# A change to a kernel

A Trainium2 kernel in raw Bass. Each change is traced through the code before it is run; then its result is given, and at the end why.

## The inputs

The reference program's inputs, by name, type and shape:

~~~text
x: float32 [4, 2048, 512]
ctx_2048: float32 [4, 77, 1024]
mask_BxS2_if0: int32 [4, 77]
L0_xattn_W_in: float32 [512, 512]
L0_xattn_b_in: float32 [512]
L0_xattn_g_res: float32 [512]
L0_xattn_g_init: float32 [1024]
L0_ffn_clip_x: float32 [1]
L0_ffn_clip_down: float32 [1]
L0_ffn_w_gate: float32 [1408, 512]
L0_ffn_w_up: float32 [1408, 512]
L0_ffn_w_down: float32 [512, 1408]
~~~

## The kernel

This version passes the check below. Parts that the changes do not touch are left out, as marked.

~~~python
import math
from contextlib import ExitStack
import numpy as np
import concourse.bass as bass
from concourse import mybir
F32 = mybir.dt.float32
F16 = mybir.dt.float16
BF16 = mybir.dt.bfloat16
I32 = mybir.dt.int32
ALU = mybir.AluOpType
ACT = mybir.ActivationFunctionType
AX = mybir.AxisListType
P = 128
BATCH, SEQ, D = 4, 2048, 512
DG = 1024
NP = 77
INNER = 1408
TILES = BATCH * SEQ // P
GT = 4
GROUPS = TILES // GT
GTOK = GT * P
KC = D // P
IC = INNER // P
PAIRS = GROUPS // 2
PT = 2 * GT
PARTS = ((0, 4), (4, 8), (8, IC))
LN_EPS, RMS_EPS, EPSILON = 1e-5, 1e-5, 1e-3
QMAX = 127.0
MAGIC = 1.5 * 2.0 ** 23
X_UP = 2.0 ** 11
W_TOP = 256.0
HOT = 2.0 ** 15
TAB_TOP = X_UP * W_TOP / HOT
def at_least(eng, sem, value):
    if not isinstance(value, int) or value > 0:
        eng.wait_ge(sem, value)
def build(nc, x_in, ctx_in, lens_in, w_in, b_in, g_res, g_init, clip_x, clip_down, w_gate, w_up, w_down, out):
    x_v = x_in.rearrange("b s d -> (b s) d").rearrange("(g p j) d -> g p (j d)", g=GROUPS, p=P)
    out_v = out.rearrange("b s d -> (b s) d").rearrange("(g p j) d -> g p (j d)", g=GROUPS, p=P)
    h_dram = nc.dram_tensor("h_spill", [GROUPS, P, IC * GTOK], F32).ap()
    es = ExitStack()
    with es:
        def sb(name, shape, dt):
            return es.enter_context(nc.sbuf_tensor(name, shape, dt))
        def sem(name):
            return es.enter_context(nc.semaphore(name))
# ... lines 47 to 52 left out
        work = sb("work", [P, 44032 // 4], F32)
# ... lines 54 to 57 left out
        def view(lo, n_bytes, dt):
            return work[:, lo // 4:(lo + n_bytes) // 4].bitcast(dt)
# ... lines 60 to 77 left out
        def scratch(lo, n_bytes, dt):
            return xs[:, lo // 4:(lo + n_bytes) // 4].bitcast(dt)
        w_raw = scratch(32768, 8192, F32).rearrange("p (c d) -> p c d", c=KC)
        squares = scratch(32768, 4096, F32)[0:NP, :]
        ctx_s = scratch(40960, 16384, F32)[0:NP, :].rearrange("q (b d) -> q b d", b=BATCH)
# ... lines 83 to 100 left out
        def small(name, n, dt=F32):
            return sb(name, [P, n], dt)
# ... lines 103 to 107 left out
        EARLY = TILES - PT
# ... lines 109 to 136 left out
        NAMES = ("wtop", "wtop_all", "inv_m", "w_up", "tab_up", "down", "clipx", "clipd", "sigx", "sigd",
                 "xsq", "xsq_all", "xmax", "xscale", "xinv", "hmax", "hmax_all", "hscale", "hinv", "tmp", "tmp2")
        def s(name, n=1):
            k = NAMES.index(name)
            return sc[:, k:k + n]
        bank = [es.enter_context(nc.psum_tensor(f"bank{i}", [P, 512], F32)) for i in range(8)]
        psT, psO, psSq = bank[0:2], bank[2:4], bank[4:6]
        psG, psU, psX = bank[0:2], bank[2:4], bank[4:6]
        psF = bank[0:2] + bank[6:8]
        (clips_loaded, cols_loaded, rows_loaded, lens_loaded, gcol_loaded, ctx_loaded, win_loaded, id_made, tri_made, lmat_made,
         pool_step, dve_step, act_step, w_turned, w_taken, lens_ready, ends_done, ctx_var, ctx_std, ctx_normed,
         dep_done, dep_taken, dep_ready, ge_ready, counted, cnt_taken, hot_done, clips_exp, to_reduce, reduced, w_scale_ready,
         whi_done, tabhi_done, tablo_done, sdrow_done, sdrow_taken, scratch_free) = [sem(n) for n in (
            "clips_loaded cols_loaded rows_loaded lens_loaded gcol_loaded ctx_loaded win_loaded id_made tri_made lmat_made "
            "pool_step dve_step act_step w_turned w_taken lens_ready ends_done ctx_var ctx_std ctx_normed "
            "dep_done dep_taken dep_ready ge_ready counted cnt_taken hot_done clips_exp to_reduce reduced w_scale_ready "
            "whi_done tabhi_done tablo_done sdrow_done sdrow_taken scratch_free").split()]
        (gu_loaded, gu_max_done, gu_inv_ready, gu_shifted, gu_nat_ready, gu_turned, dn_loaded, dn_max_done,
         dn_scale_done, dn_inv_ready, gu_scale_done, dn_shifted, dn_nat_ready, dn_turned) = [
            sem(n) for n in (
                "gu_loaded gu_max_done gu_inv_ready gu_shifted gu_nat_ready gu_turned dn_loaded dn_max_done "
                "dn_scale_done dn_inv_ready gu_scale_done dn_shifted dn_nat_ready dn_turned").split()]
        weights_taken = [sem("weights_taken6"), sem("weights_taken7")]
        x_loaded = [sem("x_loaded_even"), sem("x_loaded_odd")]
        (stats_done, aggr_done, var_ready, std_ready, rr_done, norm_ready, xn_done, turned, hi_done, lo_done,
         mm_done, x2_done, mean_done, sq_done, max_done) = [sem(n) for n in (
            "stats_done aggr_done var_ready std_ready rr_done norm_ready xn_done turned hi_done lo_done "
            "mm_done x2_done mean_done sq_done max_done").split()]
        (xvar_ready, xstd_done, first_ready, first_scaled, first_rounded, first_done, xinv_ready, sgu_ready,
         xmax_ready, xroot_done, xscale_ready, v_done, rnd_done, xq_done, xq_turned,
         xqT_done, gate_done, up_done, silu_done, h_done, hmax_done, hrun_done, hscale_ready) = [sem(n) for n in (
            "xvar_ready xstd_done first_ready first_scaled first_rounded first_done xinv_ready sgu_ready "
            "xmax_ready xroot_done xscale_ready v_done rnd_done xq_done xq_turned "
            "xqT_done gate_done up_done silu_done h_done hmax_done hrun_done hscale_ready").split()]
        h_stored = [sem(f"h_stored{p}") for p in range(3)]
        h_loaded = [[sem(f"h_loaded{b}{p}") for p in range(3)] for b in range(2)]
        (hs_first, hr_first, hq_first, hs_done, hr_done, hq_done, part_used, y_summed, y_scaled, y_added,
         y_added_dve) = [sem(n) for n in (
            "hs_first hr_first hq_first hs_done hr_done hq_done part_used y_summed y_scaled y_added "
            "y_added_dve").split()]
        stored = [sem("stored_even"), sem("stored_odd")]
        block = es.enter_context(nc.Block())
        class At:
            def __init__(self, i):
                self.i = i
                self.static = isinstance(i, int)
            def tile(self, off):
                return PT * self.i + off
            def group(self, off):
                return 2 * self.i + off
            def chunk(self, off):
                return 2 * IC * self.i + off
            def col(self, off):
                t = self.tile(off)
                return slice(t, t + 1) if self.static else bass.ds(t, 1)
            def batch(self, off):
                return self.tile(off) // (SEQ // P)
            def loads(self, n):
                return self.i + (n + 1) // 2
            def has(self, off, unit, total):
                return not self.static or 0 <= unit * self.i + off < total
        def gu_chunks(at):
            return 2 if not at.static else max(0, min(2, IC - 2 * at.i))
        def gu_before(at):
            return 2 if not at.static else (gu_chunks(At(at.i - 1)) if at.i else 0)
        def gu_count(at):
            return 4 * at.i if not at.static else min(4 * at.i, 2 * IC)
        def has_dn(at):
            return not at.static or at.i < KC
        def dn_before(at):
            return not at.static or 1 <= at.i <= KC
        def weight_pairs(eng, body):
            body(At(0))
            with eng.Fori(1, KC) as i:
                body(At(i))
            for i in range(KC, PAIRS):
                body(At(i))
        CHUNKS = SEQ // 512
        PIECES = [(b, c) for b in range(BATCH) for c in (*range(CHUNKS), "recurrence")]
        for b, place in ((1, 11), (BATCH - 1, 15)):
            PIECES.remove((b, "recurrence"))
            PIECES.insert(place, (b, "recurrence"))
        FIRST = CHUNKS + 1
        def pieces_of(m):
            return PIECES[FIRST + 2 * m:FIRST + 2 * m + 2]
        def by_dve(at, off, j):
            if not at.static or at.group(off) < GROUPS - 2:
                return False
            return at.group(off) == GROUPS - 1 or j >= 2
        def pieces_h(at, h, p):
            c0, c1 = PARTS[p]
            if at.static and at.group(h) == 0 and p == 0:
                return (0, 1), (1, 2), (2, c1)
            return ((c0, c1),)
        def pairs(eng, body):
            body(At(0))
            with eng.Fori(1, PAIRS - 1) as i:
                body(At(i))
            body(At(PAIRS - 1))
        @block.sync
        def _(sp):
# ... lines 238 to 241 left out
            def load_x(at, h):
                at_least(sp, x_loaded[h], 16 * at.i)
                sp.dma_start(xs[:, bass.ds(at.group(h) * (GT * D), GT * D)],
                             x_v[at.group(h), :, :]).then_inc(x_loaded[h], 16)
# ... lines 246 to 249 left out
            def load_pair(at):
                n = gu_chunks(at)
                if n:
                    at_least(sp, gu_nat_ready, gu_count(at))
                    for w in range(2):
                        rows = w_gu[w][bass.ds(2 * at.i, n), :, :].rearrange("c p d -> p c d")
                        sp.dma_start(raw_gu[:, w * n:(w + 1) * n, :], rows).then_inc(gu_loaded, 16)
                if at.static and at.i == 6:
                    sp.wait_ge(gu_nat_ready, 2 * IC)
                load_x(At(at.i + 1), 0)
                if has_dn(at):
                    at_least(sp, dn_nat_ready, at.i)
                    sp.dma_start(raw_dn, w_dn[at.i, :, :]).then_inc(dn_loaded, 16)
                if at.static and at.i == 5:
                    sp.wait_ge(dn_nat_ready, KC)
                if at.static and at.i == 6:
# ... lines 266 to 268 left out
            load_pair(At(0))
            sp.wait_ge(scratch_free, 1)
            with sp.Fori(1, KC) as i:
                load_pair(At(i))
            for i in range(KC, PAIRS - 1):
                load_pair(At(i))
            def store_h(at):
                for h in range(2):
                    if at.static and at.group(h) == GROUPS - 1:
                        continue
                    for p, (c0, c1) in enumerate(PARTS):
                        sp.wait_ge(h_done, at.chunk(IC * h + c1))
                        sp.dma_start(h_dram[at.group(h), :, c0 * GTOK:c1 * GTOK],
                                     h2[:, c0:c1, :].rearrange("p c n -> p (c n)")).then_inc(h_stored[p], 16)
            pairs(sp, store_h)
            def load_h(group, b):
                for p, (c0, c1) in enumerate(PARTS):
                    yield lambda p=p, c0=c0, c1=c1: sp.dma_start(
                        hin[b][:, c0:c1, :].rearrange("p c n -> p (c n)"),
                        h_dram[group, :, c0 * GTOK:c1 * GTOK]).then_inc(h_loaded[b][p], 16)
# ... lines 289 to 293 left out
            def step(at):
                for h in range(2):
                    if at.has(h + 2, 2, GROUPS):
                        for p, go in enumerate(load_h(at.group(h + 1), h)):
                            sp.wait_ge(hr_done, 3 * at.group(h) + p + 1)
                            go()
                    if at.has(h - 1, 2, GROUPS):
                        store_out(at, h - 1)
            def store_out(at, off):
                if by_dve(at, off, GT - 1):
                    sp.wait_ge(y_added, 4 * GROUPS - 6)
                    sp.wait_ge(y_added_dve, 2)
                else:
                    sp.wait_ge(y_added, 4 * at.group(off) + 4)
                group = GROUPS - 1 if at.static and at.group(off) == 0 else at.group(off - 1)
                sp.dma_start(out_v[group, :, :], xs[:, bass.ds(group * (GT * D), GT * D)]).then_inc(
                    stored[off % 2], 16)
# ... lines 311 to 320 left out
        def _(pool):
# ... lines 322 to 350 left out
            def reduce(n, one, every):
                pool.wait_ge(to_reduce, n)
                nc.gpsimd.partition_all_reduce(s(every), s(one), P, bass.bass_isa.ReduceOp.max).then_inc(reduced, 1)
            reduce(1, "wtop", "wtop_all")
            def integers(at):
                for u in range(2 * gu_chunks(at)):
                    pool.wait_ge(gu_shifted, gu_count(at) + u + 1)
                    if u == 0:
                        at_least(pool, gu_turned, 2 * at.i)
                    nc.gpsimd.tensor_tensor(nat_gu[:, u, :], raw_gu[:, u, :], magic[:, 0:1].to_broadcast([P, D]),
                                            ALU.subtract).then_inc(gu_nat_ready, 1)
                if has_dn(at):
                    pool.wait_ge(dn_shifted, at.i + 1)
                    at_least(pool, dn_turned, 2 * at.i)
                    nc.gpsimd.tensor_tensor(nat_dn, raw_dn, magic[:, 0:1].to_broadcast([P, INNER]), ALU.subtract
                                            ).then_inc(dn_nat_ready, 1)
# ... lines 367 to 369 left out
            def add_y(at):
                for m in range(PT):
                    if by_dve(at, m // GT, m % GT):
                        continue
                    t = TILES - GT + m if at.static and at.group(m // GT) == 0 else at.tile(m - GT)
                    pool.wait_ge(y_scaled, at.tile(m + 1))
                    nc.gpsimd.tensor_tensor(x2[:, t, :], x2[:, t, :], ys[:, m % GT, :], ALU.add).then_inc(y_added, 1)
            pairs(pool, add_y)
        @block.tensor
        def _(pe):
# ... lines 380 to 387 left out
            for k in range(KC):
# ... lines 389 to 391 left out
                last.then_inc(w_turned, 1)
            def piece(b, c):
                n = PIECES.index((b, c))
                ps = bank[6 + n % 2][0:NP, :]
                if n >= 2:
                    b2, c2 = PIECES[n - 2]
                    if c2 == "recurrence":
                        pe.wait_ge(dep_taken, b2 + 1)
                    else:
                        pe.wait_ge(cnt_taken, CHUNKS * b2 + c2 + 1)
                if c == "recurrence":
                    pe.wait_ge(ctx_normed, min(b, 1) + 1)
                    nc.tensor.matmul(ps, lmat_r[:, b, :], ctx_s[:, b, 0:D], start=True, stop=True).then_inc(dep_done, 1)
                else:
                    if c == 0:
                        pe.wait_ge(ge_ready, b + 1)
                    nc.tensor.matmul(ps, ones16, ge[:, b % 2, c * 512:(c + 1) * 512], start=True, stop=True
                                     ).then_inc(counted, 1)
            for c in range(CHUNKS):
                piece(0, c)
            def turn(at, off):
                pe.wait_ge(xn_done, at.tile(off + 1))
                at_least(pe, lo_done, at.tile(off - 1))
                for k in range(KC):
                    last = nc.tensor.transpose(psT[off % 2][:, k * P:(k + 1) * P],
                                               xn[:, off % 2, k * P:(k + 1) * P], id32[:, :])
                last.then_inc(turned, 1)
            def product(at, off):
                z = off % 2
                ps = psO[z][:, :]
                pe.wait_ge(hi_done, at.tile(off + 1))
                at_least(pe, x2_done, at.tile(off - 1))
                for k in range(KC):
                    nc.tensor.matmul(ps, hiT[:, z, k, :], whi[:, k, :], start=(k == 0), stop=False)
                    nc.tensor.matmul(ps, hiT[:, z, k, :], wlo[:, k, :], start=False, stop=False)
                if at.static and at.i == 0 and off == 0:
                    pe.wait_ge(tablo_done, 1)
                one_hot = hot[:, at.group(off // GT), :, off % GT]
                b = at.batch(off)
                nc.tensor.matmul(ps, one_hot, tabhi[:, b, :], start=False, stop=False)
                nc.tensor.matmul(ps, one_hot, tablo[:, b, :], start=False, stop=False)
                pe.wait_ge(lo_done, at.tile(off + 1))
                for k in range(KC):
                    last = nc.tensor.matmul(ps, loT[:, z, k, :], whi[:, k, :], start=False, stop=(k == KC - 1))
                last.then_inc(mm_done, 1)
            def turn_gu(at):
                n = gu_before(at)
                pe.wait_ge(cnt_taken, CHUNKS * BATCH)
                pe.wait_ge(gu_nat_ready, gu_count(at))
                for w in range(2):
                    ps = bank[6 + w][:, :].bitcast(BF16).rearrange("p (c k i) -> p c k i", c=2, k=KC)
                    for c in range(n):
                        for k in range(KC):
                            last = nc.tensor.transpose(ps[:, c, k, :], nat_gu[:, w * n + c, k * P:(k + 1) * P],
                                                       id16[:, :])
                    last.then_inc(gu_turned, 1)
            def turn_dn(at, z):
                if z == 0:
                    pe.wait_ge(dn_nat_ready, at.i)
                pe.wait_ge(weights_taken[z], 2 * at.i - 1)
                ps = bank[6 + z][:, :].bitcast(BF16).rearrange("p (c e) -> p c e", e=P)
                for c in range(8 * z, min(8 * z + 8, IC)):
                    last = nc.tensor.transpose(ps[:, c - 8 * z, :], nat_dn[:, c * P:(c + 1) * P], id16[:, :])
                last.then_inc(dn_turned, 1)
            def phase1(at):
                for m in range(PT):
                    if m == 1 and gu_before(at):
                        turn_gu(at)
                    if m == 3 and dn_before(at):
                        turn_dn(at, 0)
                        turn_dn(at, 1)
                    if at.has(m + 1, PT, TILES):
                        turn(at, m + 1)
                    if at.static and at.i == 0:
                        for b, c in pieces_of(m):
                            piece(b, c)
                    product(at, m)
            pe.wait_ge(w_taken, KC)
            turn(At(0), 0)
            piece(0, "recurrence")
            weight_pairs(pe, phase1)
            pe.wait_ge(lo_done, TILES)
            for z in range(2):
                pe.wait_ge(weights_taken[z], (IC + 1) // 2 + KC)
            for j in range(GT):
                pe.wait_ge(xn_done, TILES + j + 1)
                for k in range(KC):
                    last = nc.tensor.transpose(psF[k][:, j * P:(j + 1) * P], xn[:, j % 2, k * P:(k + 1) * P], id32[:, :])
                last.then_inc(turned, 1)
            def turn_xq(at, goff, jj):
                n = 2 * at.group(goff - 1) + jj
                pe.wait_ge(xq_done, n + 1)
                at_least(pe, xqT_done, n - 1)
                ps = psX[jj][:, :].bitcast(BF16).rearrange("p (j k n) -> p j k n", j=2, k=KC)
                for j in range(2):
                    for k in range(KC):
                        last = nc.tensor.transpose(ps[:, j, k, :], xq[:, 2 * jj + j, k * P:(k + 1) * P], id16[:, :])
                last.then_inc(xq_turned, 1)
            def phase2(at):
                for h in range(2):
                    first = at.static and at.group(h) == 0
                    if not first:
                        pe.wait_ge(xqT_done, 2 * at.group(h - 1) + 2)
# ... lines 495 to 511 left out
            for c in range(KC):
                k = 2 * IC + c
                last = nc.tensor.matmul(bank[4][:, c * P:(c + 1) * P], wscale[:, k:k + 1].to_broadcast([P, P]),
                                        id32[:, :], start=True, stop=True)
            last.then_inc(sdrow_done, 1)
            def phase3(at):
                for h in range(2):
                    if at.static and at.i == 0 and h == 1:
                        pe.wait_ge(sdrow_taken, 1)
                    at_least(pe, y_scaled, at.tile(GT * (h - 1)))
                    for p, (c0, c1) in enumerate(PARTS):
# ... lines 523 to 533 left out
                        if p < 2:
                            last.then_inc(part_used, 1)
            pairs(pe, phase3)
        @block.scalar
        def _(act):
            with nc.allow_non_contiguous_dma(reason="a few hundred numbers"):
                act.dma_start(gi_col[:, :], g_init[0:D].rearrange("(k p) -> p k", p=P)).then_inc(cols_loaded, 16)
                act.dma_start(b_col[:, :], b_in.rearrange("(k p) -> p k", p=P)).then_inc(cols_loaded, 16)
            act.dma_start(s("clipx"), clip_x.rearrange("(o d) -> o d", o=1).to_broadcast([P, 1])).then_inc(clips_loaded, 16)
            act.dma_start(ctx_s, ctx_in.rearrange("b q d -> q b d")).then_inc(ctx_loaded, 16)
            act.dma_start(s("clipd"), clip_down.rearrange("(o d) -> o d", o=1).to_broadcast([P, 1])).then_inc(
                clips_loaded, 16)
            act.dma_start(gi_row, g_init[0:D].rearrange("(o d) -> o d", o=1).to_broadcast([NP, D])).then_inc(
                rows_loaded, 16)
            act.dma_start(b_row, b_in.rearrange("(o d) -> o d", o=1).to_broadcast([NP, D])).then_inc(rows_loaded, 16)
            def square_ctx(b):
                if b:
                    act.wait_ge(act_step, b)
                nc.scalar.activation(squares, ctx_s[:, b, :], ACT.Square,
                                     accum_out=css[0:NP, b:b + 1]).then_inc(act_step, 1)
            def root_ctx(b0, b1):
                act.wait_ge(ctx_var, b0 + 1 if b0 == 0 else 2)
                nc.scalar.activation(css[0:NP, BATCH + b0:BATCH + b1], css[0:NP, BATCH + b0:BATCH + b1], ACT.Sqrt
                                     ).then_inc(ctx_std, 1)
            def count(b, c):
                act.wait_ge(counted, CHUNKS * b + c + 1)
                if b >= 2 and c == 0:
                    act.wait_ge(hot_done, b - 1)
                nc.scalar.activation(cnt[:, b % 2, c * 512:(c + 1) * 512], bank[6 + PIECES.index((b, c)) % 2][0:NP, :],
                                     ACT.Relu, bias=minus_one[0:NP, :]).then_inc(cnt_taken, 1)
            def high_tab(b):
                act.wait_ge(dep_ready, b + 1)
                nc.scalar.activation(tabhi[:, b, :], dep[:, b, :], ACT.Copy, scale=s("tab_up")[0:NP, :]
                                     ).then_inc(tabhi_done, 1)
            def normalise(at, off):
                if off % GT == 0:
                    act.wait_ge(norm_ready, at.group(off // GT) + 1)
                at_least(act, turned, at.tile(off - 1))
                z, g = off % 2, off // GT % 2
                c = GT * g + off % GT
                nc.scalar.activation(xn[:, z, :], x2[:, at.tile(off), :], ACT.Identity, scale=rr[:, c:c + 1],
                                     bias=nm[:, c:c + 1]).then_inc(xn_done, 1)
            def high(at, off):
                act.wait_ge(turned, at.tile(off + 1))
                at_least(act, mm_done, at.tile(off - 1))
                z = off % 2
                nc.scalar.copy(hiT[:, z].rearrange("p k n -> p (k n)"), psT[z][:, :]).then_inc(hi_done, 1)
            def squares2(at, off):
                act.wait_ge(mean_done, at.tile(off + 1))
                at_least(act, max_done, at.tile(off - 1))
                t = at.tile(off)
                nc.scalar.activation(psSq[off % 2][:, :], x2[:, t, :], ACT.Square, bias=nm2[:, at.col(off)],
                                     accum_out=ssq[:, at.col(off)]).then_inc(sq_done, 1)
            def root(at, goff):
                z = goff % 2
                act.wait_ge(var_ready, at.group(goff) + 1)
                nc.scalar.activation(vv[:, GT * z:GT * z + GT], vv[:, GT * z:GT * z + GT], ACT.Sqrt
                                     ).then_inc(std_ready, 1)
            def shift_gu(at, u):
                if u == 0:
                    act.wait_ge(gu_inv_ready, at.i + 1)
                nc.scalar.activation(raw_gu[:, u, :], raw_gu[:, u, :], ACT.Identity, scale=winv[:, u:u + 1],
                                     bias=magic[:, 0:1]).then_inc(gu_shifted, 1)
            def shift_dn(at):
                act.wait_ge(dn_inv_ready, at.i + 1)
                nc.scalar.activation(raw_dn, raw_dn, ACT.Identity, scale=winv[:, 4:5], bias=magic[:, 0:1]
                                     ).then_inc(dn_shifted, 1)
            def take_gu(at, w):
                n = gu_before(at)
                act.wait_ge(gu_turned, 2 * at.i - 1 + w)
                ps = bank[6 + w][:, :].bitcast(BF16).rearrange("p (c k i) -> p k c i", c=2, k=KC)
                to = wguT[:, w, :, bass.ds((at.i - 1) * (2 * P), n * P)].rearrange("p k (c i) -> p k c i", c=n)
                nc.scalar.copy(to, ps[:, :, 0:n, :]).then_inc(weights_taken[w], 1)
            def take_dn(at, z):
                act.wait_ge(dn_turned, 2 * at.i - 1 + z)
                ps = bank[6 + z][:, :].bitcast(BF16).rearrange("p (c e) -> p c e", e=P)
                c0, c1 = 8 * z, min(8 * z + 8, IC)
                nc.scalar.copy(wdT[:, c0:c1, bass.ds((at.i - 1) * P, P)], ps[:, 0:c1 - c0, :]).then_inc(weights_taken[z], 1)
            def phase1(at):
                for m in range(PT):
                    if at.has(m + 1, PT, TILES):
                        high(at, m + 1)
                    if m % GT == 1 and at.has(m // GT + 1, 2, GROUPS):
                        root(at, m // GT + 1)
                    if at.has(m + 2, PT, TILES):
                        normalise(at, m + 2)
                    if m in (1, 2) and gu_before(at):
                        take_gu(at, m - 1)
# ... lines 622 to 626 left out
                    if m == 7 and has_dn(at):
                        shift_dn(at)
                    if at.static and at.i == 0:
                        setup_part(m)
                    if at.static and at.i == PAIRS - 1:
                        if m == 3:
                            act.wait_ge(xvar_ready, 1)
# ... lines 634 to 638 left out
            def normalise_first(j):
                if j == 0:
                    act.wait_ge(first_ready, 1)
                act.wait_ge(turned, TILES + j - 1)
                nc.scalar.activation(xn[:, j % 2, :], x2[:, j, :], ACT.Identity, scale=r2[:, j:j + 1],
                                     bias=bq[:, j:j + 1]).then_inc(xn_done, 1)
            def setup_part(m):
                for b, c in pieces_of(m):
                    if c != "recurrence":
                        count(b, c)
                if m == 0:
                    for b in range(1, BATCH):
                        square_ctx(b)
                if m == 1:
                    root_ctx(1, BATCH)
                for b, when in ((1, 4), (2, 5), (3, 6)):
                    if m == when:
                        high_tab(b)
            for c in range(CHUNKS):
                count(0, c)
            act.wait_ge(clips_loaded, 32)
            nc.scalar.activation(s("sigx", 2), s("clipx", 2), ACT.Exp, scale=-1.0).then_inc(clips_exp, 1)
            root(At(0), 0)
            act.wait_ge(ctx_loaded, 16)
            act.wait_ge(w_turned, KC)
            square_ctx(0)
            normalise(At(0), 0)
            root_ctx(0, 1)
            act.wait_ge(w_scale_ready, 1)
            for k in range(KC):
                nc.scalar.activation(whi[:, k, :], wp[:, k, :], ACT.Copy, scale=s("w_up")).then_inc(whi_done, 1)
            normalise(At(0), 1)
            high(At(0), 0)
            high_tab(0)
            weight_pairs(act, phase1)
            squares2(At(PAIRS), -2)
            squares2(At(PAIRS), -1)
            act.wait_ge(xvar_ready, 2)
            nc.scalar.activation(r2[:, EARLY:], t64[:, EARLY:], ACT.Sqrt).then_inc(xstd_done, 1)
            normalise_first(2)
            normalise_first(3)
            act.wait_ge(xmax_ready, 1)
            nc.scalar.activation(s("xmax"), s("xsq_all"), ACT.Sqrt).then_inc(xroot_done, 1)
# ... lines 682 to 689 left out
            def scale_x(at, goff, j):
                if at.static and at.group(goff) == 1 and j == 0:
                    act.wait_ge(first_rounded, KC)
                    act.wait_ge(xscale_ready, 1)
                at_least(act, rnd_done, 2 * at.group(goff - 1) + j // 2)
                off = GT * goff + j
                nc.scalar.activation(v2[:, j % 2, :], x2[:, at.tile(off), :], ACT.Identity, scale=r2[:, at.col(off)],
                                     bias=bq[:, at.col(off)]).then_inc(v_done, 1)
            def take_xqT(at, goff, jj):
                act.wait_ge(xq_turned, 2 * at.group(goff - 1) + jj + 1)
                ps = psX[jj][:, :].bitcast(BF16).rearrange("p (j k n) -> p j k n", j=2, k=KC)
                to = xqT[:, goff % 2, :, 2 * jj * P:2 * (jj + 1) * P].rearrange("p k (j n) -> p j k n", j=2)
                nc.scalar.copy(to, ps).then_inc(xqT_done, 1)
# ... lines 703 to 717 left out
            def scale_h(at, h):
                for p, (c0, c1) in enumerate(PARTS):
                    if h % 2 or not (at.static and at.group(h) == 0):
                        act.wait_ge(h_loaded[h % 2][p], 16 * at.loads(h))
                    for lo, hi in pieces_h(at, h, p):
                        part = hin[h % 2][:, lo:hi, :].rearrange("p c n -> p (c n)")
                        nc.scalar.activation(part, part, ACT.Identity, scale=s("hinv"), bias=magic[:, 0:1]
                                             ).then_inc(hs_first if hi < c1 else hs_done, 1)
            def phase3(at):
                for h in range(2):
                    if at.has(h + 1, 2, GROUPS):
                        scale_h(at, h + 1)
# ... lines 730 to 732 left out
        def _(dve):
            steps = [0]
            def link(ins):
                steps[0] += 1
                ins.then_inc(dve_step, 1)
                dve.wait_ge(dve_step, steps[0])
# ... lines 739 to 757 left out
            def reached(b):
                if b >= 2:
                    dve.wait_ge(counted, CHUNKS * (b - 1))
                nc.vector.tensor_scalar(ge[:, b % 2, :], iota_t, pos[:, b:b + 1], first[0:NP, b:b + 1],
                                        ALU.is_ge, ALU.mult).then_inc(ge_ready, 1)
# ... lines 763 to 779 left out
            nc.vector.tensor_scalar(s("wtop"), s("wtop"), 1e-30, None, ALU.max).then_inc(to_reduce, 1)
            def var_ctx(b0, b1):
                dve.wait_ge(act_step, b1)
                nc.vector.tensor_scalar(css[0:NP, BATCH + b0:BATCH + b1], css[0:NP, b0:b1], 1.0 / DG, RMS_EPS,
                                        ALU.mult, ALU.add).then_inc(ctx_var, 1)
            def norm_ctx(b0, b1):
                dve.wait_ge(ctx_std, min(b0, 1) + 1)
                dve.wait_ge(lmat_made, 3)
                link(nc.vector.reciprocal(css[0:NP, 2 * BATCH + b0:2 * BATCH + b1], css[0:NP, BATCH + b0:BATCH + b1]))
                for b in range(b0, b1):
                    k = 2 * BATCH + b
                    last = nc.vector.tensor_scalar(lmat_r[:, b, :], lmat, css[0:NP, k:k + 1], None, ALU.mult)
                last.then_inc(ctx_normed, 1)
            def one_hot(b):
                dve.wait_ge(cnt_taken, CHUNKS * (b + 1))
                nc.vector.tensor_scalar(hot_b[:, b, :], cnt[:, b % 2, :], pcol[0:NP, :], HOT,
                                        ALU.is_equal, ALU.mult).then_inc(hot_done, 1)
            def table(b):
                dve.wait_ge(dep_done, b + 1)
                if b == 0:
                    dve.wait_ge(rows_loaded, 32)
                nc.vector.tensor_tensor(dep[:, b, :], bank[6 + PIECES.index((b, "recurrence")) % 2][0:NP, :], gi_row,
                                        ALU.mult).then_inc(dep_taken, 1)
                dve.wait_ge(dep_taken, b + 1)
                nc.vector.tensor_tensor(dep[:, b, :], dep[:, b, :], b_row, ALU.add).then_inc(dep_ready, 1)
            def low_tab(b):
                dve.wait_ge(tabhi_done, b + 1)
                nc.vector.scalar_tensor_tensor(tablo[:, b, :], dep[:, b, :], s("tab_up")[0:NP, :], tabhi[:, b, :],
                                               ALU.mult, ALU.subtract).then_inc(tablo_done, 1)
            def bn(at, off):
                if off % GT == 0:
                    dve.wait_ge(x_loaded[off // GT % 2], 16 * at.loads(off // GT + 1))
                nc.vector.bn_stats(stv[:, off // GT % 2, off % GT, :], x2[:, at.tile(off), :]).then_inc(stats_done, 1)
            def gather(at, goff):
                z = goff % 2
                for j in range(GT):
                    nc.vector.bn_aggr(mvv[:, z, j, :], stv[:, z, j, :]).then_inc(aggr_done, 1)
                dve.wait_ge(aggr_done, at.tile(GT * goff + GT))
                nc.vector.tensor_scalar(vv[:, GT * z:GT * z + GT], mvv[:, z, :, 1], (1.0 + RMS_EPS) / X_UP ** 2,
                                        LN_EPS * RMS_EPS / X_UP ** 2, ALU.mult, ALU.add).then_inc(var_ready, 1)
            def inverse(at, goff):
                z = goff % 2
                c = slice(GT * z, GT * z + GT)
                dve.wait_ge(std_ready, at.group(goff) + 1)
                nc.vector.reciprocal(rr[:, c], vv[:, c]).then_inc(rr_done, 1)
                dve.wait_ge(rr_done, at.group(goff) + 1)
                nc.vector.scalar_tensor_tensor(nm[:, c], mvv[:, z, :, 0], -1.0, rr[:, c], ALU.mult, ALU.mult
                                               ).then_inc(norm_ready, 1)
            def low_part(at, off):
                z = off % 2
                dve.wait_ge(hi_done, at.tile(off + 1))
                at_least(dve, mm_done, at.tile(off - 1))
                nc.vector.tensor_tensor(loT[:, z].rearrange("p k n -> p (k n)"), psT[z][:, :],
                                        hiT[:, z].rearrange("p k n -> p (k n)"), ALU.subtract).then_inc(lo_done, 1)
            def residual(at, off):
                dve.wait_ge(mm_done, at.tile(off + 1))
                t = at.tile(off)
                nc.vector.scalar_tensor_tensor(x2[:, t, :], psO[off % 2][:, :], s("down"), x2[:, t, :], ALU.mult,
                                               ALU.add, accum_out=sum2[:, off % PT:off % PT + 1]).then_inc(x2_done, 1)
            def mean(at, off):
                dve.wait_ge(x2_done, at.tile(off + 1))
                nc.vector.tensor_scalar(nm2[:, at.col(off)], sum2[:, off % PT:off % PT + 1], -1.0 / D, None, ALU.mult
                                        ).then_inc(mean_done, 1)
            def largest(at, off):
                dve.wait_ge(sq_done, at.tile(off + 1))
                nc.vector.tensor_reduce(msq[:, at.col(off)], psSq[off % 2][:, :], AX.X, ALU.max).then_inc(max_done, 1)
            def max_dn(at):
                dve.wait_ge(dn_loaded, 16 * at.i + 16)
                nc.vector.tensor_reduce(wmax[:, 4:5], raw_dn, AX.X, ALU.max, apply_absolute_value=True
                                        ).then_inc(dn_max_done, 1)
            def scale_dn(at):
                dve.wait_ge(dn_max_done, at.i + 1)
                k = 2 * IC + at.i
                col = slice(k, k + 1) if at.static else bass.ds(k, 1)
                nc.vector.tensor_scalar(wmax[:, 4:5], wmax[:, 4:5], 1.0 / QMAX, None, ALU.mult).then_inc(dn_scale_done, 1)
                dve.wait_ge(dn_scale_done, at.i + 1)
                at_least(dve, dn_shifted, at.i)
                nc.vector.reciprocal(winv[:, 4:5], wmax[:, 4:5]).then_inc(dn_inv_ready, 1)
                nc.vector.tensor_copy(wscale[:, col], wmax[:, 4:5])
            def max_gu(at, u):
                if u == 0:
                    dve.wait_ge(gu_loaded, 32 * at.i + 32)
                nc.vector.tensor_reduce(wmax[:, u:u + 1], raw_gu[:, u, :], AX.X, ALU.max, apply_absolute_value=True
                                        ).then_inc(gu_max_done, 1)
            def scale_gu(at):
                n = gu_chunks(at)
                dve.wait_ge(gu_max_done, gu_count(at) + 2 * n)
                nc.vector.tensor_scalar(wmax[:, 0:2 * n], wmax[:, 0:2 * n], 1.0 / QMAX, None, ALU.mult
                                        ).then_inc(gu_scale_done, 1)
                dve.wait_ge(gu_scale_done, at.i + 1)
                at_least(dve, gu_shifted, gu_count(at))
                nc.vector.reciprocal(winv[:, 0:2 * n], wmax[:, 0:2 * n]).then_inc(gu_inv_ready, 1)
                nc.vector.tensor_copy(wsc[:, :, bass.ds(2 * at.i, n)],
                                      wmax[:, 0:2 * n].rearrange("p (w c) -> p w c", w=2))
            def phase1(at):
                for m in range(PT):
# ... lines 876 to 887 left out
                    if m % GT == 0 and group_next:
                        dve.wait_ge(stats_done, at.tile(GT * goff + GT))
# ... lines 890 to 902 left out
                    if m == 6 and has_dn(at):
                        scale_dn(at)
                    if at.static and at.i == 0:
                        setup_part(m)
                    if at.static and at.i == PAIRS - 1 and m == 2:
                        dve.wait_ge(sq_done, EARLY)
                        nc.vector.tensor_scalar(t64[:, 0:EARLY], ssq[:, 0:EARLY], 1.0 / D, LN_EPS, ALU.mult, ALU.add
                                                ).then_inc(xvar_ready, 1)
                    if at.static and at.i == PAIRS - 1 and m == 4:
                        early_norms()
            def newton(root, square, tmp):
                link(nc.vector.reciprocal(tmp, root))
                link(nc.vector.tensor_tensor(tmp, tmp, square, ALU.mult))
                link(nc.vector.tensor_tensor(tmp, tmp, root, ALU.add))
                link(nc.vector.tensor_scalar(root, tmp, 0.5, None, ALU.mult))
            def early_norms():
                e = slice(0, EARLY)
                dve.wait_ge(max_done, EARLY)
                link(nc.vector.reciprocal(tmp64[:, e], t64[:, e]))
                link(nc.vector.tensor_tensor(tmp64[:, e], tmp64[:, e], msq[:, e], ALU.mult))
                link(nc.vector.tensor_reduce(xpart[:, 0:1], tmp64[:, e], AX.X, ALU.max))
                dve.wait_ge(xstd_done, 1)
                newton(r2[:, e], t64[:, e], tmp64[:, e])
                link(nc.vector.reciprocal(r2[:, e], r2[:, e]))
                nc.vector.tensor_tensor(bq[:, 0:GT], nm2[:, 0:GT], r2[:, 0:GT], ALU.mult).then_inc(first_ready, 1)
            def setup_part(m):
                if m == 0:
                    reached(2)
                if m == 1:
                    var_ctx(1, BATCH)
                if m == 2:
                    norm_ctx(1, BATCH)
                    one_hot(1)
                    reached(3)
                if m == 3:
                    table(1)
                if m == 4:
                    low_tab(1)
                    table(2)
                if m == 5:
                    one_hot(2)
                    low_tab(2)
                    table(3)
                if m == 6:
                    low_tab(3)
                if m == 7:
                    one_hot(3)
                    dve.wait_ge(clips_exp, 1)
                    link(nc.vector.tensor_scalar(s("sigx", 2), s("sigx", 2), 1.0, None, ALU.add))
                    link(nc.vector.reciprocal(s("sigx", 2), s("sigx", 2)))
                    nc.vector.tensor_scalar(s("sigx", 2), s("sigx", 2), 1.0 / QMAX, None, ALU.mult).then_inc(
                        scratch_free, 1)
            for j in range(GT):
                bn(At(0), j)
            dve.wait_ge(stats_done, GT)
            gather(At(0), 0)
            dve.wait_ge(reduced, 1)
            link(nc.vector.reciprocal(s("inv_m"), s("wtop_all")))
            nc.vector.tensor_scalar(s("w_up"), s("inv_m"), W_TOP, None, ALU.mult).then_inc(w_scale_ready, 1)
            nc.vector.tensor_scalar(s("down"), s("wtop_all"), 1.0 / (X_UP * W_TOP), None, ALU.mult)
            nc.vector.tensor_scalar(s("tab_up"), s("inv_m"), TAB_TOP, None, ALU.mult).then_inc(w_scale_ready, 1)
            inverse(At(0), 0)
            one_hot(0)
            var_ctx(0, 1)
            norm_ctx(0, 1)
            dve.wait_ge(w_scale_ready, 2)
            for k in range(KC):
                dve.wait_ge(whi_done, k + 1)
                nc.vector.scalar_tensor_tensor(wlo[:, k, :], wp[:, k, :], s("w_up"), whi[:, k, :], ALU.mult,
                                               ALU.subtract)
            table(0)
            low_part(At(0), 0)
            reached(1)
            low_tab(0)
            bn(At(0), GT)
            bn(At(0), GT + 1)
            weight_pairs(dve, phase1)
            end = At(PAIRS)
            residual(end, -1)
            mean(end, -1)
            largest(end, -3)
            largest(end, -2)
            late = slice(EARLY, TILES)
# ... lines 986 to 1006 left out
            for k in range(KC):
                dve.wait_ge(first_scaled, k + 1)
                nc.vector.tensor_scalar(xqT[:, 0, k, :], v2[:, k % 2, :], MAGIC, QMAX, ALU.subtract, ALU.min
                                        ).then_inc(first_rounded, 1)
                dve.wait_ge(first_rounded, k + 1)
                nc.vector.tensor_scalar(xqT[:, 0, k, :], xqT[:, 0, k, :], -QMAX - 1.0, None, ALU.max
                                        ).then_inc(first_done, 1)
            def round_x(at, goff, jj):
                n = 2 * at.group(goff - 1) + jj
                dve.wait_ge(v_done, 2 * n + 2)
                at_least(dve, xq_turned, n - 1)
                part = xq[:, 2 * jj:2 * jj + 2, :]
                nc.vector.tensor_scalar(part, v2, MAGIC, MAGIC, ALU.add, ALU.subtract).then_inc(rnd_done, 1)
                dve.wait_ge(rnd_done, n + 1)
                nc.vector.tensor_scalar(part, part, QMAX, -QMAX - 1.0, ALU.min, ALU.max).then_inc(xq_done, 1)
            def largest_h(at, n):
                dve.wait_ge(h_done, at.chunk(n + 1))
                nc.vector.tensor_reduce(hm[:, n:n + 1], h2[:, n % IC, :], AX.X, ALU.max, apply_absolute_value=True
                                        ).then_inc(hmax_done, 1)
# ... lines 1026 to 1049 left out
            def round_h(at, h):
                for p, (c0, c1) in enumerate(PARTS):
# ... lines 1052 to 1054 left out
                    else:
                        at_least(dve, y_summed, at.tile(GT * h))
# ... lines 1057 to 1071 left out
            def scale_y(at, off):
                for j in range(GT):
                    dve.wait_ge(y_summed, at.tile(GT * off + j + 1))
                    if by_dve(at, off - 1, j):
                        dve.wait_ge(y_added_dve, j - 1)
                    else:
                        at_least(dve, y_added, at.tile(GT * (off - 1) + j + 1))
                    nc.vector.scalar_tensor_tensor(ys[:, j, :], bank[4 * (off % 2) + j][:, :], s("hscale"),
                                                   sdrow, ALU.mult, ALU.mult).then_inc(y_scaled, 1)
                    if by_dve(at, off, j):
                        dve.wait_ge(y_scaled, at.tile(GT * off + j + 1))
                        t = TILES - 2 * GT + j + (0 if at.group(off) == GROUPS - 1 else -GT)
                        nc.vector.tensor_tensor(x2[:, t, :], x2[:, t, :], ys[:, j, :], ALU.add).then_inc(y_added_dve, 1)
            def phase3(at):
                for h in range(2):
                    if at.has(h - 1, 2, GROUPS):
                        scale_y(at, h - 1)
                    if at.has(h + 1, 2, GROUPS):
                        round_h(at, h + 1)
            round_h(At(0), 0)
            dve.wait_ge(sdrow_done, 1)
            nc.vector.tensor_copy(sdrow, bank[4][:, :]).then_inc(sdrow_taken, 1)
            pairs(dve, phase3)
            scale_y(At(PAIRS), -1)
INPUTS = ("x", "ctx_2048", "mask_BxS2_if0", "L0_xattn_W_in", "L0_xattn_b_in", "L0_xattn_g_res", "L0_xattn_g_init",
          "L0_ffn_clip_x", "L0_ffn_clip_down", "L0_ffn_w_gate", "L0_ffn_w_up", "L0_ffn_w_down")
def kernel(**inputs):
# ... lines 1099 to 1104 left out
    for name in INPUTS:
        a = np.ascontiguousarray(inputs[name])
        arrays[name] = a
        args.append(nc.dram_tensor(name, a.shape, mybir.dt.from_np(a.dtype), kind="ExternalInput").ap())
    out = nc.dram_tensor("out", (BATCH, SEQ, D), mybir.dt.float32, kind="ExternalOutput").ap()
# ... lines 1110 to 1113 left out
~~~

## The check

Each version is built for the chip and then run in the instruction-level simulator with its race detector on. The run must end, and the outputs must be finite and agree with the reference within bounds. A version can fail by a data race, a semaphore race, a deadlock, NaN or inf, wrong values, a read of memory that it has not written, or a refusal by the build. The simulator fills memory that was never written with NaN and refuses most reads of bytes that still belong to an earlier tile. The race detector takes semaphore waits and drains, with what follows from them, as order. Queue order serves between TensorE's matmuls and transposes, except in the row-tile case below; on another engine it does not order a compute instruction's write after an earlier compute instruction's read, whatever the distance. It also counts as data races, when nothing orders them, two engines on one PSUM bank and 32-partition quadrant, reads included; two matmuls from different row tiles of one tiling mode into one bank and quadrant; and two Pool instructions in which different Q7 cores both read or both write the same 16 partitions, the cores being counted from each operand's start partition. A wait on an engine's compute instruction covers its earlier compute instructions. Most reads of SBUF or PSUM bytes last written under another tensor's name are refused, padding included.

## Change 1, to the kernel above

~~~diff
--- before.py
+++ after.py
@@ -146,11 +146,11 @@
         (clips_loaded, cols_loaded, rows_loaded, lens_loaded, gcol_loaded, ctx_loaded, win_loaded, id_made, tri_made, lmat_made,
          pool_step, dve_step, act_step, w_turned, w_taken, lens_ready, ends_done, ctx_var, ctx_std, ctx_normed,
          dep_done, dep_taken, dep_ready, ge_ready, counted, cnt_taken, hot_done, clips_exp, to_reduce, reduced, w_scale_ready,
-         whi_done, tabhi_done, tablo_done, sdrow_done, sdrow_taken, scratch_free) = [sem(n) for n in (
+         whi_done, wlo_done, tabhi_done, tablo_done, sdrow_done, sdrow_taken, scratch_free) = [sem(n) for n in (
             "clips_loaded cols_loaded rows_loaded lens_loaded gcol_loaded ctx_loaded win_loaded id_made tri_made lmat_made "
             "pool_step dve_step act_step w_turned w_taken lens_ready ends_done ctx_var ctx_std ctx_normed "
             "dep_done dep_taken dep_ready ge_ready counted cnt_taken hot_done clips_exp to_reduce reduced w_scale_ready "
-            "whi_done tabhi_done tablo_done sdrow_done sdrow_taken scratch_free").split()]
+            "whi_done wlo_done tabhi_done tablo_done sdrow_done sdrow_taken scratch_free").split()]
         (gu_loaded, gu_max_done, gu_inv_ready, gu_shifted, gu_nat_ready, gu_turned, dn_loaded, dn_max_done,
          dn_scale_done, dn_inv_ready, gu_scale_done, dn_shifted, dn_nat_ready, dn_turned) = [
             sem(n) for n in (
@@ -213,7 +213,7 @@
                 body(At(i))
         CHUNKS = SEQ // 512
         PIECES = [(b, c) for b in range(BATCH) for c in (*range(CHUNKS), "recurrence")]
-        for b, place in ((1, 11), (BATCH - 1, 15)):
+        for b, place in ((1, 11), (BATCH - 1, 17)):
             PIECES.remove((b, "recurrence"))
             PIECES.insert(place, (b, "recurrence"))
         FIRST = CHUNKS + 1
@@ -423,6 +423,8 @@
                 at_least(pe, x2_done, at.tile(off - 1))
                 for k in range(KC):
                     nc.tensor.matmul(ps, hiT[:, z, k, :], whi[:, k, :], start=(k == 0), stop=False)
+                    if at.static and at.i == 0 and off == 0:
+                        pe.wait_ge(wlo_done, k + 1)
                     nc.tensor.matmul(ps, hiT[:, z, k, :], wlo[:, k, :], start=False, stop=False)
                 if at.static and at.i == 0 and off == 0:
                     pe.wait_ge(tablo_done, 1)
@@ -462,13 +464,13 @@
                         turn_dn(at, 1)
                     if at.has(m + 1, PT, TILES):
                         turn(at, m + 1)
+                    product(at, m)
                     if at.static and at.i == 0:
                         for b, c in pieces_of(m):
                             piece(b, c)
-                    product(at, m)
             pe.wait_ge(w_taken, KC)
+            piece(0, "recurrence")
             turn(At(0), 0)
-            piece(0, "recurrence")
             weight_pairs(pe, phase1)
             pe.wait_ge(lo_done, TILES)
             for z in range(2):
@@ -540,9 +542,9 @@
                 act.dma_start(gi_col[:, :], g_init[0:D].rearrange("(k p) -> p k", p=P)).then_inc(cols_loaded, 16)
                 act.dma_start(b_col[:, :], b_in.rearrange("(k p) -> p k", p=P)).then_inc(cols_loaded, 16)
             act.dma_start(s("clipx"), clip_x.rearrange("(o d) -> o d", o=1).to_broadcast([P, 1])).then_inc(clips_loaded, 16)
-            act.dma_start(ctx_s, ctx_in.rearrange("b q d -> q b d")).then_inc(ctx_loaded, 16)
             act.dma_start(s("clipd"), clip_down.rearrange("(o d) -> o d", o=1).to_broadcast([P, 1])).then_inc(
                 clips_loaded, 16)
+            act.dma_start(ctx_s, ctx_in.rearrange("b q d -> q b d")).then_inc(ctx_loaded, 16)
             act.dma_start(gi_row, g_init[0:D].rearrange("(o d) -> o d", o=1).to_broadcast([NP, D])).then_inc(
                 rows_loaded, 16)
             act.dma_start(b_row, b_in.rearrange("(o d) -> o d", o=1).to_broadcast([NP, D])).then_inc(rows_loaded, 16)
@@ -651,24 +653,26 @@
                         square_ctx(b)
                 if m == 1:
                     root_ctx(1, BATCH)
-                for b, when in ((1, 4), (2, 5), (3, 6)):
+                for b, when in ((1, 4), (2, 5), (3, 7)):
                     if m == when:
                         high_tab(b)
             for c in range(CHUNKS):
                 count(0, c)
             act.wait_ge(clips_loaded, 32)
             nc.scalar.activation(s("sigx", 2), s("clipx", 2), ACT.Exp, scale=-1.0).then_inc(clips_exp, 1)
-            root(At(0), 0)
             act.wait_ge(ctx_loaded, 16)
             act.wait_ge(w_turned, KC)
             square_ctx(0)
-            normalise(At(0), 0)
             root_ctx(0, 1)
+            root(At(0), 0)
             act.wait_ge(w_scale_ready, 1)
             for k in range(KC):
                 nc.scalar.activation(whi[:, k, :], wp[:, k, :], ACT.Copy, scale=s("w_up")).then_inc(whi_done, 1)
+                if k == 0:
+                    normalise(At(0), 0)
             normalise(At(0), 1)
             high(At(0), 0)
+            act.wait_ge(w_scale_ready, 2)
             high_tab(0)
             weight_pairs(act, phase1)
             squares2(At(PAIRS), -2)
@@ -942,10 +946,10 @@
                 if m == 5:
                     one_hot(2)
                     low_tab(2)
+                if m == 6:
                     table(3)
-                if m == 6:
+                if m == 7:
                     low_tab(3)
-                if m == 7:
                     one_hot(3)
                     dve.wait_ge(clips_exp, 1)
                     link(nc.vector.tensor_scalar(s("sigx", 2), s("sigx", 2), 1.0, None, ALU.add))
@@ -954,6 +958,9 @@
                         scratch_free, 1)
             for j in range(GT):
                 bn(At(0), j)
+                if j == 1:
+                    var_ctx(0, 1)
+            norm_ctx(0, 1)
             dve.wait_ge(stats_done, GT)
             gather(At(0), 0)
             dve.wait_ge(reduced, 1)
@@ -963,17 +970,15 @@
             nc.vector.tensor_scalar(s("tab_up"), s("inv_m"), TAB_TOP, None, ALU.mult).then_inc(w_scale_ready, 1)
             inverse(At(0), 0)
             one_hot(0)
-            var_ctx(0, 1)
-            norm_ctx(0, 1)
+            table(0)
             dve.wait_ge(w_scale_ready, 2)
             for k in range(KC):
                 dve.wait_ge(whi_done, k + 1)
                 nc.vector.scalar_tensor_tensor(wlo[:, k, :], wp[:, k, :], s("w_up"), whi[:, k, :], ALU.mult,
-                                               ALU.subtract)
-            table(0)
+                                               ALU.subtract).then_inc(wlo_done, 1)
             low_part(At(0), 0)
+            low_tab(0)
             reached(1)
-            low_tab(0)
             bn(At(0), GT)
             bn(At(0), GT + 1)
             weight_pairs(dve, phase1)
~~~

### Trace

1. The diff in order.
- A semaphore `wlo_done` is added in both the tuple and the string, after `whi_done`.
- `PIECES` moves the batch 3 recurrence from place 15 to 17.
- `product` gains `pe.wait_ge(wlo_done, k + 1)` at tile 0.
- PE `phase1` issues `product(at, m)` before the pieces. `piece(0, "recurrence")` precedes `turn(At(0), 0)`.
- The ACT queue swaps the clipd and ctx DMAs.
- `high_tab(3)` moves from m=6 to m=7.
- The ACT prelude is reordered: `root_ctx(0, 1)`, then `root(At(0), 0)`, with `normalise(At(0), 0)` after the first `whi`, and a new wait `w_scale_ready` 2.
- On DVE `table(3)` goes to m=6 and `low_tab(3)` to m=7. `var_ctx(0, 1)` and `norm_ctx(0, 1)` move into the opening, `table(0)` before the `wlo` loop, and `low_tab(0)` before `reached(1)`.

2. Names and semaphore space. Both lists insert `wlo_done` at the same place, so names and objects still pair. Semaphores: 38+14+2+2+15+23+3+6+11+2 = 116 in the printed lists, and the Trainium skill's overview gives 256 per core. Closed.

3. The piece list. After both moves: 0-3 are b0 counts, 4 rec0, 5-8 b1 counts, 9 and 10 are (2,0),(2,1), 11 rec1, 12 and 13 are (2,2),(2,3), 14 rec2, 15 and 16 are (3,0),(3,1), 17 rec3, 18 and 19 are (3,2),(3,3). `FIRST` = 5, so m=5 has 15,16, m=6 has 17,18, and m=7 has 19. All 20 are issued once. The counts stay in (b, c) order, so `counted` and `cnt_taken` formulas hold.

4. Banks 6 and 7. Do the reuse waits still protect them? Piece 17 (bank 7) waits on piece 15: `cnt_taken` 13. Piece 18 (bank 6) waits for piece 16: 14. Piece 19 (bank 7) waits for `dep_taken` 4. `table(3)` reads bank 6 + 17 % 2 = 7, found by index, so the same bank. Later `turn_gu` waits `cnt_taken` 16, which follows piece 19 and hence `dep_taken` 4. Piece 16 waits `dep_taken` 3 for bank 6, written by piece 14. No conflict.

5. First product, now before pieces 5 and 6. Previously piece 5's `ge_ready` 2 stood in front of it. Which reads lose cover?
- `whi`: `hi_done` 1 comes from ACT after all four `whi` copies, so covered.
- `wlo[:, k, :]`: now `wlo_done` k+1, incremented by each DVE write. Values 1 to 4 meet waits 1 to 4.
- `hot`, `tabhi`, `tablo`: `tablo_done` 1 follows `one_hot(0)` on DVE, and that DVE instruction had waited `tabhi_done` 1.
- psO bank 2 follows `w_taken` KC. The early transposes are partly left out, but this wait stays ahead.
Later products are behind these waits on the same queue. Closed.

6. Prelude for a cycle. DVE: bn 0,1, then `var_ctx` waits `act_step` 1. ACT reaches `square_ctx(0)` after counts, clips, ctx and `w_turned`. None needs later DVE work: counts need `ge_ready` 1, given by hidden earlier DVE lines. ACT `root_ctx(0,1)` waits `ctx_var` 1, and DVE `norm_ctx` waits `ctx_std` 1 and `lmat_made` 3. Pool's matrix lines are left out; the `reduce` that the old order waited for comes after the hidden Pool lines 322-350, and nothing printed ties them to `gather`. Then DVE `gather` gives `var_ready` 1, ACT `root` gives `std_ready` 1, and DVE issues `w_scale_ready` 1,2 before `inverse`. ACT does `whi` 0, and `normalise` waits `norm_ready` 1 from `inverse`, which does not wait on `whi`. No cycle.

7. `table(0)` before `wlo`. It waits `dep_done` 1. PE issues rec0 before `turn(0)`, needing `cnt_taken` 3 and `ctx_normed` 1, both already supplied. Then `turn(0)` gets `xn_done` 1, ACT `high(0)` gets `turned` 1, `low_part(0)` gets `hi_done` 1, and `high_tab(0)` gets `w_scale_ready` 2 and `dep_ready` 1. `low_tab(0)` gets `tabhi_done` 1, and only then does `reached(1)` run. PE m=0: `turn(1)` has `xn_done` 2, product 0 gets `tablo_done` and `lo_done`, then piece 5 gets `ge_ready` 2 and piece 6 `dep_taken` 1. It moves.

8. Operands of the moved instructions. Is `tab_up` visible to ACT? `w_scale_ready` 2 is posted by its write. `w_up` for `wlo` stands behind DVE's own wait for 2. `var_ctx` reads css[0] after `act_step` 1; `norm_ctx` reads css[4] after `ctx_std` 1. rec0 reads `ctx_s` behind `ctx_normed`, itself behind ACT's `ctx_loaded` wait. `squares` over `w_raw` still follows `w_turned` KC.

9. Middle trips of pair 0 (DVE `phase1` partly left out; its tile order is fixed by prelude and tail: `low_part` m+1, `residual` m-1).
- m=3: rec1 needs `ctx_normed` 2 (DVE m=2) and `cnt_taken` 9 (ACT m=2).
- m=4: piece 13 needs `dep_taken` 2 from `table(1)` at m=3; ACT `count(2,3)`, then `high_tab(1)`, frees `low_tab(1)`. `table(2)` reads rec2, issued after product 4, which needs only `x2_done` 3 and `lo_done` 5, from DVE m=3.
- m=5: piece 16 needs `dep_taken` 3, DVE m=4. `one_hot(2)` needs `cnt_taken` 12, ACT m=4.

10. m=6 and m=7. Product 6 needs `lo_done` 7 and `x2_done` 5 (DVE m=5). Then rec3 needs `cnt_taken` 13, and `table(3)` proceeds. At m=7 DVE `low_tab(3)` waits `tabhi_done` 4; ACT's `high_tab(3)` is behind `count(3,3)`, behind piece 19, behind product 7. Does product 7 need DVE after `low_tab(3)`? It needs `lo_done` 8 and `x2_done` 6, both DVE m=6. Piece 19 needs `dep_taken` 4, also m=6. `one_hot(3)` then has `cnt_taken` 16. No circle.

11. `cnt` and `ge` reuse. `count(2,0)` waits `hot_done` 1, `count(3,0)` waits 2. `reached(2)` waits `counted` 4, `reached(3)` 8. Unaffected by the moved recurrence.

12. Scratch lifetime. `scratch_free` is the last DVE increment of m=7, still after `low_tab(3)` (reads `dep`, with ACT's read behind `tabhi_done` 4), after rec3's read of `ctx_s` (`dep_done` 4) and after all counts (`cnt_taken` 16). The sync queue waits for it before `load_pair(At(1))`. Some buffer placements are left out, so overlap of `dep` with `work` cannot be checked.

13. DMA swap: `clips_loaded` is awaited at its full 32 and ctx at 16, so order is immaterial. Tables of batches 1-3 are first used at pairs 2, 4 and 6, far behind PE's later waits on ACT and DVE.

14. Weighing. No fault was met. The riskiest new access is product 0's read of `wlo`, now ahead of piece 5's wait; `pe.wait_ge(wlo_done, k + 1)` closes it. The next is the m=7 chain of `low_tab(3)`, closed by product 7 needing only DVE m=6. What remains is hidden buffer overlap. The forecast is a pass.

Verdict before the run: it passes the check (chance of passing: 88 in 100).

### Result

The version passed the check.

## Why change 1 passed

A near version failed with a data race:

~~~text
RaceCondition: Single-core race (core 0)
READ(work) without proper synchronization with prior op WRITE(work) which is DVE instruction #47, but this READ is only synchronized with DVE instructions through #43.
Prior Instruction I-4595 : DVE TensorScalarPtr wait:S[whi_done]>=1 out=[dt.float16@work_set+2048:[[22016, 128], [1, 512]]] in=[dt.float32@xs_set+14336:[[32768, 128], [1, 512]], dt.float32@sc_set+3:[[24, 128], [1, 1]], dt.float16@work_set:[[22016, 128], [1, 512]]] op0=AluOpType.mult reverse0=False op1=AluOpType.subtract reverse1=False apply_transpose=False is_tensor_scalar_addr=False is_scalar_tensor_tensor=True is_tensor_tensor_scan=False negate_second_output=False 
[cut]
~~~

From that version to this one:

~~~diff
--- before.py
+++ after.py
@@ -147,9 +147,9 @@
          pool_step, dve_step, act_step, w_turned, w_taken, lens_ready, ends_done, ctx_var, ctx_std, ctx_normed,
          dep_done, dep_taken, dep_ready, ge_ready, counted, cnt_taken, hot_done, clips_exp, to_reduce, reduced, w_scale_ready,
-         whi_done, tabhi_done, tablo_done, sdrow_done, sdrow_taken, scratch_free) = [sem(n) for n in (
+         whi_done, wlo_done, tabhi_done, tablo_done, sdrow_done, sdrow_taken, scratch_free) = [sem(n) for n in (
             "clips_loaded cols_loaded rows_loaded lens_loaded gcol_loaded ctx_loaded win_loaded id_made tri_made lmat_made "
             "pool_step dve_step act_step w_turned w_taken lens_ready ends_done ctx_var ctx_std ctx_normed "
             "dep_done dep_taken dep_ready ge_ready counted cnt_taken hot_done clips_exp to_reduce reduced w_scale_ready "
-            "whi_done tabhi_done tablo_done sdrow_done sdrow_taken scratch_free").split()]
+            "whi_done wlo_done tabhi_done tablo_done sdrow_done sdrow_taken scratch_free").split()]
         (gu_loaded, gu_max_done, gu_inv_ready, gu_shifted, gu_nat_ready, gu_turned, dn_loaded, dn_max_done,
          dn_scale_done, dn_inv_ready, gu_scale_done, dn_shifted, dn_nat_ready, dn_turned) = [
@@ -424,4 +424,6 @@
                 for k in range(KC):
                     nc.tensor.matmul(ps, hiT[:, z, k, :], whi[:, k, :], start=(k == 0), stop=False)
+                    if at.static and at.i == 0 and off == 0:
+                        pe.wait_ge(wlo_done, k + 1)
                     nc.tensor.matmul(ps, hiT[:, z, k, :], wlo[:, k, :], start=False, stop=False)
                 if at.static and at.i == 0 and off == 0:
@@ -974,5 +976,5 @@
                 dve.wait_ge(whi_done, k + 1)
                 nc.vector.scalar_tensor_tensor(wlo[:, k, :], wp[:, k, :], s("w_up"), whi[:, k, :], ALU.mult,
-                                               ALU.subtract)
+                                               ALU.subtract).then_inc(wlo_done, 1)
             low_part(At(0), 0)
             low_tab(0)
~~~

The easiest break is tile 0's read of `wlo`. `product(at, m)` now runs ahead of the pieces. Piece 5's wait for `ge_ready` 2, which `reached(1)` posts after the `wlo` loop, no longer stands before it. `hi_done` 1 covers `whi`, but nothing DVE does after `norm_ready` 1. The waits for `tablo_done` and `lo_done` come after the `wlo` matmuls.

This version gives each `wlo` write `.then_inc(wlo_done, 1)`, and PE waits `pe.wait_ge(wlo_done, k + 1)` before each first-tile read.

The near version lacks exactly that. Its message names a DVE write that waits `S[whi_done]>=1`, reads `xs_set` and `sc_set+3` and writes `work_set+2048`: the first `wlo` write, #47. The reader was ordered only through #43. Its own line is cut, so it is likely tile 0's first `wlo` matmul. Counting back over two `table(0)` instructions and `one_hot(0)`, #43 is likely the last instruction of `inverse(At(0), 0)`, which posts `norm_ready`.

The deciding rule comes from the check's text: the detector takes waits as order, and a wait on an engine's compute instruction covers its earlier compute instructions. The message applies it. The moved batch 3 recurrence also holds: piece 17 uses bank 7, `table(3)` finds that bank by index, and piece 19 waits `dep_taken` 4.

The trace in hindsight. The forecast was right. Step 5 decided it: it named the lost cover of `ge_ready` 2 and closed it with `wlo_done`.

Step 9 is false in "needs only x2_done 3 and lo_done 5": product 4 also waits `hi_done` 5. Step 14 is false in "product 7 needing only DVE m=6": it also waits `hi_done` 8 from ACT. Neither changes the finding.

Step 6 rested on left-out Pool and DVE lines, step 9 on a tile order inferred for the partly left-out DVE `phase1`, and step 12 left the overlap of `dep` with `work` open. The pass settles these for the simulator's check; a chip run is not run.

To carry over. When a consumer moves ahead of another instruction on its queue, check whether that instruction's wait was the only thing ordering one of the consumer's operands, and whether a wait that covers the operand's last write now stands before the first read.
